# A change to a kernel

A Trainium2 kernel in raw Bass for eight cores. Each change is traced through the code before it is run; then its result is given, and at the end why.

## The inputs

From the reference program:

~~~python
kernel_name = 'mk_sandwich_d1_jaxref_1024_01be95'
def setup_inputs(seed: int = 0):
    np.random.seed(seed)
    _w = jnp.asarray
    def _L0_attn_setup():
        import jax, jax.numpy as jnp
        import numpy as np
        key = jax.random.key(seed)
        k1, k2, k3 = jax.random.split(key, 3)
        N, S, D = (8, 2048, 1024)
        x = jax.random.normal(k1, (N, S, D), dtype=jnp.float32)
        std = np.sqrt(2.0 / D).astype(np.float32)
        w_lhs = jax.random.normal(k2, (1, 1, D), dtype=jnp.float32) * std
        w_rhs = jax.random.normal(k3, (1, 1, D), dtype=jnp.float32) * std
        return {'x': x, 'w_lhs': w_lhs, 'w_rhs': w_rhs}
    _L0_attn_in = _L0_attn_setup()
    def _L0_ffn_setup():
        import jax, jax.numpy as jnp
        import numpy as np
        N_EXPERTS = 8
        TOP_K = 2
        D_MODEL = 1024
        HIDDEN = 4096
        ROUTED_H = 1024
        BATCH, SEQ = (2, 4096)
        key = jax.random.key(seed)
        ks = jax.random.split(key, 8)
        std = 0.02
        return {'x': jax.random.normal(ks[0], (BATCH, SEQ, D_MODEL), dtype=jnp.float32), 'w12': std * jax.random.normal(ks[1], (N_EXPERTS, 2 * ROUTED_H, D_MODEL), dtype=jnp.float32), 'w3': std * jax.random.normal(ks[2], (N_EXPERTS, D_MODEL, ROUTED_H), dtype=jnp.float32), 'shared_w1': std * jax.random.normal(ks[3], (HIDDEN, D_MODEL), dtype=jnp.float32), 'shared_w2': std * jax.random.normal(ks[4], (HIDDEN, D_MODEL), dtype=jnp.float32), 'shared_w3': std * jax.random.normal(ks[5], (D_MODEL, HIDDEN), dtype=jnp.float32), 'router_w': std * jax.random.normal(ks[6], (N_EXPERTS, D_MODEL), dtype=jnp.float32), 'expert_bias': jnp.zeros((N_EXPERTS,), dtype=jnp.float32)}
    _L0_ffn_in = _L0_ffn_setup()
    _d = {
        "L0_attn_x": _L0_attn_in["x"],
        "L0_attn_w_lhs": _L0_attn_in["w_lhs"],
        "L0_attn_w_rhs": _L0_attn_in["w_rhs"],
        "L0_ffn_w12": _L0_ffn_in["w12"],
        "L0_ffn_w3": _L0_ffn_in["w3"],
        "L0_ffn_shared_w1": _L0_ffn_in["shared_w1"],
        "L0_ffn_shared_w2": _L0_ffn_in["shared_w2"],
        "L0_ffn_shared_w3": _L0_ffn_in["shared_w3"],
        "L0_ffn_router_w": _L0_ffn_in["router_w"],
        "L0_ffn_expert_bias": _L0_ffn_in["expert_bias"],
    }
    _x0 = _d["L0_attn_x"]
    _d["L0_attn_x"] = jax.random.normal(jax.random.fold_in(jax.random.key(seed), 1), (8, 2048, 1024), dtype=_x0.dtype)
    del _x0
    return _d
~~~

## The kernel

This version passes the check below. Parts that the changes do not touch are left out, as marked.

~~~python
import numpy as np
import concourse.bass as bass
import concourse.mybir as mybir
from concourse.bass_utils import run_bass_kernel_spmd
F32 = mybir.dt.float32
BF16 = mybir.dt.bfloat16
I32 = mybir.dt.int32
U32 = mybir.dt.uint32
AX = mybir.AxisListType.X
ALU = mybir.AluOpType
ACT = mybir.ActivationFunctionType
P = 128
D = 1024
NCD = D // P
H_SH = 4096
NEXP = 8
RH = 1024
EPS = 1e-5
KB = 1024
NT = 16
T = NT * P
S_PIECES = [3, 3, 3, 3, 3, 3, 3, 3, 3, 3, 2]
UNITS = [[(0, 0), (1, 1)]] + [[(u + 1, (u + 1) % 2)] for u in range(1, 8)] + [[(9, 1), (10, 0)]]
NSU = len(UNITS)
assert sum(S_PIECES) * P == H_SH
DG = D + 2 * NEXP
NB = 16
XS_BLOCKS = NEXP * NB + 2
YS_BLOCKS = 40
NR = 4
NCST = 2 * NR * NEXP + NB + NEXP
def _act_table_idx(nc, set_name):
    from concourse.hw_specs import get_activation_tables
    for idx, name in enumerate(get_activation_tables(nc.m.arch).keys()):
        if name == set_name:
            return idx
    raise KeyError(set_name)
def build_program():
    QB = 512
    NQB = T // QB
    QT_PER_B = QB // P
    nc = bass.Bass("TRN2", target_bir_lowering=False, dynamic_dma_scratch_size=8 * KB)
    x_d = nc.dram_tensor("x", [T, D], F32, kind="ExternalInput").ap()
    wl_d = nc.dram_tensor("wl", [P, NCD], F32, kind="ExternalInput").ap()
    wr_d = nc.dram_tensor("wr", [P, NCD], F32, kind="ExternalInput").ap()
    ws_d = [nc.dram_tensor(f"ws{u}", [P, n * 3 * KB], F32, kind="ExternalInput").ap()
            for u, n in enumerate(S_PIECES)]
    we_d = nc.dram_tensor("we", [2 * NEXP, P, 12 * KB], F32, kind="ExternalInput").ap()
    rwt_d = nc.dram_tensor("rwt", [P, NCD * NEXP], F32, kind="ExternalInput").ap()
    cst_d = nc.dram_tensor("cst", [P, 3 * P + NCST], F32, kind="ExternalInput").ap()
    x2s_d = nc.dram_tensor("x2s", [T, D], F32, kind="Internal").ap()
    xs_d = nc.dram_tensor("xs", [XS_BLOCKS * P, DG // 2], I32, kind="Internal").ap()
    ys_d = nc.dram_tensor("ys", [YS_BLOCKS * P, D], F32, kind="Internal").ap()
    out_d = nc.dram_tensor("out", [T, D], F32, kind="ExternalOutput").ap()
    ARENA_B = 215 * KB
    _arena = nc.alloc_sbuf_tensor("arena0", [P, ARENA_B], mybir.dt.uint8)
    SB_BASE = nc.lookup_mloc(_arena).addr
    def sb_at(name, shape, dtype, off):
        fb = int(np.prod(shape[1:])) * mybir.dt.size(dtype)
        assert 0 <= off and off + fb <= ARENA_B, (name, off)
        return nc.alloc_sbuf_tensor_at(name, shape, dtype, offset=SB_BASE + off)
    a_fm = sb_at("afm", [P, NCD, T], BF16, 0)
    n1_fm = sb_at("n1fm", [P, NCD, T], BF16, 32 * KB)
    n1_tm = [sb_at(f"n1tm{i}", [P, D], BF16, (68 + 2 * i) * KB) for i in range(NT)]
    P_T = [sb_at(f"pt{b}", [P, NT, QB], BF16, (100 + 16 * b) * KB) for b in range(NQB)]
    x_off = [164, 168, 172, 192, 148, 152, 156, 160]
    x_r = [sb_at(f"xr{b}", [P, D], F32, o * KB) for b, o in enumerate(x_off)]
    sq = [sb_at(f"sq{b}", [P, NCD, P], BF16, (176 + 2 * b) * KB) for b in range(2)]
    lnb = [sb_at(f"lnb{b}", [1, 512], F32, o * KB) for b, o in enumerate((180, 182))]
    negb_row = sb_at("negb", [1, T], BF16, 184 * KB)
    zrow = sb_at("zrow", [P, DG // 2], I32, 188 * KB)
    n2_t = sb_at("n2fm", [P, NCD, T], BF16, 0)
    n2_fm = [n2_t[:, c, :] for c in range(NCD)]
    x2t = [sb_at(f"x2t{b}", [P, D], F32, (176 + 4 * b) * KB) for b in range(2)]
    n2_off = [184 * KB, 184 * KB + 2 * DG, 206 * KB] + [100 * KB + 2 * DG * b for b in range(7)]
    n2_buf = [0, 1, 2, 3, 4, 5, 6, 7, 8, 9, 0, 1, 3, 4, 5, 6]
    n2tm = [sb_at(f"n2tm{b}", [P, DG], BF16, o) for b, o in enumerate(n2_off)]
    s_off = [32 * KB, 50 * KB]
    e_off = [68 * KB, 92 * KB]
    s_all = [[sb_at(f"sall_{b}_{n}", [P, n * 3, KB], BF16, s_off[b]) for n in (2, 3)] for b in range(2)]
    s_w12 = [[s_all[b][n - 2][:, 0:2 * n, :].rearrange("p (n k) (c q) -> p n k c q", k=2, q=P)
              for n in (2, 3)] for b in range(2)]
    s_w3 = [[s_all[b][n - 2][:, 2 * n:3 * n, :] for n in (2, 3)] for b in range(2)]
    e_all = [sb_at(f"eall_{h}", [P, 12, KB], BF16, e_off[h]) for h in range(2)]
    e_w12 = [e_all[h][:, 0:8, :].rearrange("p (k c2) (c1 q) -> p k (c2 c1) q", k=2, q=512) for h in range(2)]
    e_w3 = [e_all[h][:, 8:12, :] for h in range(2)]
    acc = [sb_at(f"acc{i}", [P, D], F32, (116 + 4 * i) * KB) for i in range(NT)]
    ffn_off = [180 * KB]
    def sb_ffn(name, shape, dtype):
        o = ffn_off[0]
        ffn_off[0] += (int(np.prod(shape[1:])) * mybir.dt.size(dtype) + 63) // 64 * 64
        return sb_at(name, shape, dtype, o)
    xT = sb_ffn("xT", [P, NCD, P], BF16)
    xst = sb_ffn("xst", [P, DG], BF16)
    G = sb_ffn("G", [P, D], BF16)
    GT = sb_ffn("GT", [P, NCD, P], BF16)
    sg = [sb_ffn(f"sg{b}", [P, 512], F32) for b in range(2)]
    ysb = sb_ffn("ysb", [P, D], F32)
    SG_off = ffn_off[0]
    SG = [[sb_ffn(f"SG{b}_{j}", [P, 512], BF16) for j in range(6)] for b in range(2)]
    SG_end = ffn_off[0]
    rprod, rhot = (sb_at(n, [P, P], F32, (193 * KB + i * 512)) for i, n in enumerate(("rprod", "rhot")))
    NX2 = 4
    x2r = [sb_at(f"x2r{b}", [P, D], F32, (92 + 4 * b) * KB) for b in range(NX2)]
    osb = [sb_at(f"osb{b}", [P, D], F32, (108 + 4 * b) * KB) for b in range(2)]
    pp = SG_off
    def sb_seq(name, shape, dtype):
        nonlocal pp
        t = sb_at(name, shape, dtype, pp)
        fb = int(np.prod(shape[1:])) * mybir.dt.size(dtype)
        pp += (fb + 63) // 64 * 64
        return t
    wlv = sb_seq("wlv", [P, NCD], F32)
    wrv = sb_seq("wrv", [P, NCD], F32)
    wprod = sb_seq("wprod", [P, NCD], F32)
    tinyv = sb_seq("tinyv", [P, 1], F32)
    zf = sb_seq("zf", [P, P], F32)
    mv1 = sb_seq("mv1", [P, 2 * NT], F32)
    ve1, r1, nm1 = (sb_seq(n, [P, NT], F32) for n in ("ve1", "r1", "nm1"))
    assert pp <= 206 * KB and 206 * KB + 2 * DG <= SG_end
    pp = SG_end
    mhalf = sb_seq("mhalf", [P, 1], F32)
    onesb = sb_seq("onesb", [P, P], BF16)
    idnb = sb_seq("idnb", [P, P], BF16)
    ltri = sb_seq("ltri", [P, P], BF16)
    rwt_sb = sb_seq("rwt", [P, NCD, NEXP], BF16)
    RC = NR * NEXP
    csts = sb_seq("csts", [P, NCST], F32)
    biasr, iotaE, thr, base0 = (csts[:, 0:RC], csts[:, RC:2 * RC], csts[:, 2 * RC:2 * RC + NB],
                                csts[:, 2 * RC + NB:NCST])
    sc, vsc, mx8, ixf, E1, E2, tmp, prod = (
        sb_seq(n, [P, RC], F32) for n in ("sc", "vsc", "mx8", "ixf", "E1", "E2", "tmp", "prod"))
    ix8 = sb_seq("ix8", [P, RC], U32)
    M = sb_seq("M", [P, RC], BF16)
    base, cnt8, nb8, inc8, st8, one8, delta = (
        sb_seq(n, [P, NEXP], F32) for n in ("base", "cnt8", "nb8", "inc8", "st8", "one8", "delta"))
    slot = [sb_seq(f"slot{k}", [P, NT], F32) for k in range(2)]
    eF = [sb_seq(f"eF{k}", [P, NT], F32) for k in range(2)]
    idy = [sb_seq(f"idy{k}", [P, NT], U32) for k in range(2)]
    idx = [sb_seq(f"idx{k}", [P, NT], U32) for k in range(2)]
    gate = sb_seq("gate", [P, NEXP], F32)
    gs_i = sb_seq("gs_i", [P, NEXP], I32)
    ge_i = sb_seq("ge_i", [P, NEXP], I32)
    gap_i = sb_seq("gap_i", [P, NEXP], I32)
    shift = sb_seq("shift", [P, NT], F32)
    mvy, mv2 = (sb_seq(n, [P, 2 * NT], F32) for n in ("mvy", "mv2"))
    vey, ry, d2y, ve2, r2, nm2, den = (
        sb_seq(n, [P, NT], F32) for n in ("vey", "ry", "d2y", "ve2", "r2", "nm2", "den"))
    bns = [sb_seq(f"bns{b}", [P, 12], F32) for b in range(2)]
    mv, vpe, rstd, nmr, bnst = mv2, ve2, r2, nm2, bns
    assert pp <= ARENA_B, f"persist overflow {pp}"
    class Ps:
        def __init__(self):
            self.gs = []
        def alloc(self, name, shape, dtype=F32):
            g = nc.psum_tensor(name, shape, dtype)
            h = g.__enter__()
            self.gs.append(g)
            return h
        def close(self):
            for g in reversed(self.gs):
                g.__exit__(None, None, None)
            self.gs = []
# ... lines 164 to 186 left out
    def mksem(name):
        g = nc.semaphore(name)
        h = g.__enter__()
        sem_guards.append(g)
        return h
    names = ("s_c s_w s_cg s_z x20 x21 "
             "pe act dve pool ws0 ws1 we0 we1 "
             "yg0 yg1 yg2 yg3 yk0 yk1 yk2 yk3 xr0 xr1 xr2 xr3 os0 os1 "
             "cr_ha cr_hb cr_h1a cr_h2a cr_h1b cr_h2b cr_sa cr_sb cr_tp cr_gt cr_o cr_of "
             "cr_xp cr_xT cr_xl cr_xf cr_y cr_ys").split()
    names += [f"xl{i}" for i in range(8)]
    names += [f"sct{i}" for i in range(len(n2tm))]
    S = {n: mksem(n) for n in names}
    cnt = {n: 0 for n in names}
    _sem_name = {id(S[n]): n for n in names}
    def inc(s, n=1):
        cnt[_sem_name[id(s)]] += n
        return cnt[_sem_name[id(s)]]
    def cur(s):
        return cnt[_sem_name[id(s)]]
    ops = {"sync": [], "gpsimd": [], "tensor": [], "scalar": [], "vector": []}
    def E(eng, fn, drain=False):
        ops[eng].append((fn, drain))
    def W(eng, s, v):
        E(eng, lambda e, s=s, v=v: e.wait_ge(s, v))
    def dma(eng, out_ap, in_ap, s):
        v = inc(s, 16)
        E(eng, lambda e, o=out_ap, i=in_ap, ss=s: e.dma_start(out=o, in_=i).then_inc(ss, 16))
        return v
    x_tiled = x_d.rearrange("(n p) d -> n p d", p=P)
    x2s_tiled = x2s_d.rearrange("(n p) d -> n p d", p=P)
    xs_z = xs_d.rearrange("(n p) d -> p n d", p=P)
    ys_z = ys_d.rearrange("(n p) (a d) -> p n a d", p=P, d=P)
    out_tiled = out_d.rearrange("(n p) d -> n p d", p=P)
    TBL_LNEXP = _act_table_idx(nc, "natural_log_exp_and_others")
    TBL_SIG = _act_table_idx(nc, "sigmoid_and_others")
    TBL_SILU = _act_table_idx(nc, "silu_and_others")
    def load_table(idx):
        E("scalar", lambda e, idx=idx: e.add_instruction(
            mybir.InstLoadActFuncSet(name=nc.get_next_instruction_name(),
                                     act_func_set_id=idx, ins=[], outs=[])))
    load_table(TBL_LNEXP)
    waited = {}
    def wt(eng, tok):
        if tok is None:
            return
        if tok[0] == "dec":
            E(eng, lambda e: e.wait_ge(S[tok[1]], tok[2]).then_inc(S[tok[1]], -tok[2]))
        elif tok[0] == "peek":
            W(eng, S[tok[1]], tok[2])
        elif waited.get((eng, tok[0]), 0) < tok[1]:
            waited[(eng, tok[0])] = tok[1]
            W(eng, S[tok[0]], tok[1])
    def put(eng, fn, sem, drain=False):
        v = inc(S[sem])
        E(eng, lambda e: fn(e).then_inc(S[sem], 1), drain)
        return (sem, v)
    def give(eng, fn, sem):
        E(eng, lambda e: fn(e).then_inc(S[sem], 1))
    def credit(eng, sem, n=1):
        E(eng, lambda e: e.sem_inc(S[sem], n))
    def mm(out, lhsT, rhs, start, stop):
        return lambda e: e.matmul(out, lhsT, rhs, start=start, stop=stop, skip_group_check=True)
    def load(eng, out, in_, sem):
        return (sem, dma(eng, out, in_, S[sem]))
    def load_s_piece(p):
        n, sl = S_PIECES[p], slot_of[p]
        dma("gpsimd", s_all[sl][n - 2][:, 0:2 * n, :],
            ws_d[p][:, 0:n * 2 * KB].rearrange("p (a b) -> p a b", b=KB), S[f"ws{sl}"])
        dma("gpsimd", s_all[sl][n - 2][:, 2 * n:3 * n, :],
            ws_d[p][:, n * 2 * KB:n * 3 * KB].rearrange("p (a b) -> p a b", b=KB), S[f"ws{sl}"])
        s_loaded[p] = (f"ws{sl}", cur(S[f"ws{sl}"]))
    def load_e_half(k, h):
        for q in range(3):
            dma("gpsimd", e_all[h][:, 4 * q:4 * q + 4, :],
                we_d[2 * k + h, :, 4 * q * KB:(4 * q + 4) * KB].rearrange("p (a b) -> p a b", b=KB),
                S[f"we{h}"])
        e_loaded[(k, h)] = (f"we{h}", cur(S[f"we{h}"]))
    s_loaded, e_loaded = {}, {}
    slot_of = {p: sl for unit in UNITS for p, sl in unit}
    tiles_of = [[(p, sl, j) for p, sl in unit for j in range(S_PIECES[p])] for unit in UNITS]
    def V(fn, drain=True):
        E("vector", fn, drain)
    NXB = len(x_r)
    x_free, x_tok = {}, {}
    def x_load(n, buf):
        wt("sync", x_free.get(buf))
        x_tok[n] = load("sync", x_r[buf][:], x_tiled[n % NT], f"xl{buf}")
    load_table(TBL_LNEXP)
# ... lines 276 to 282 left out
        c_tok = load("sync", t_[:], o_, "s_c")
    for t_, o_ in ((idnb[:], cst_d[:, P:2 * P]), (onesb[:], cst_d[:, 0:P]), (ltri[:], cst_d[:, 2 * P:3 * P]),
                   (rwt_sb[:].rearrange("p c e -> p (c e)"), rwt_d[:, :])):
        cg_tok = load("gpsimd", t_, o_, "s_cg")
    E("vector", lambda e: e.memset(mhalf[:], -0.5))
    E("vector", lambda e: e.memset(tinyv[:], 1e-30))
    E("vector", lambda e: e.memset(zrow[:], 0))
    z_tok = put("vector", lambda e: e.memset(zf[:], 0.0), "dve")
    wt("gpsimd", z_tok)
    wt("scalar", z_tok)
    wt("tensor", cg_tok)
    def moments(src, i, mv_):
        b = i % 2
        V(lambda e: e.bn_stats(bns[b][:, 0:6], src[:, 0:512]), False)
        V(lambda e: e.bn_stats(bns[b][:, 6:12], src[:, 512:1024]))
        V(lambda e: e.bn_aggr(mv_[:, 2 * i:2 * i + 2], bns[b][:]))
    def rsqrt(i, r_, ve_, tok):
        wt("gpsimd", tok)
        return put("gpsimd", lambda e: e.tensor_tensor(r_[:, i:i + 1], ve_[:, i:i + 1], mhalf[:], ALU.pow), "pool")
    r1_tok, n1_tok, tp_tok, n1f_tok, af_tok, sq_tok, brow_tok = {}, {}, {}, {}, {}, {}, {}
    negb_tok, brow_free, lnb_free = {}, {}, {}
# ... lines 304 to 307 left out
    def tile(i):
        return slice(i * P, (i + 1) * P)
    def ln1_stats(i):
        wt("vector", x_tok[i])
        moments(x_r[i % NXB], i, mv1)
        t = put("vector", lambda e: e.tensor_scalar(
            ve1[:, i:i + 1], mv1[:, 2 * i + 1:2 * i + 2], float(EPS), None, ALU.add), "dve")
        r1_tok[i] = rsqrt(i, r1, ve1, t)
    def ln1_apply(i):
        wt("vector", r1_tok[i])
        t = put("vector", lambda e: e.tensor_scalar(
            nm1[:, i:i + 1], mv1[:, 2 * i:2 * i + 1], r1[:, i:i + 1], -1.0, ALU.mult, ALU.mult), "dve")
        wt("scalar", x_tok[i])
        wt("scalar", t)
# ... lines 322 to 325 left out
    def ln1_T(i):
        wt("tensor", n1_tok[i])
        wt("tensor", n1f_tok.get(i - 2))
        for c in range(NCD):
            f = lambda e, c=c: e.transpose(tp[i % 2][:, c, :], n1_tm[i][:, c * P:(c + 1) * P], idnb[:])
            if c == NCD - 1:
                tp_tok[i] = put("tensor", f, "pe")
            else:
                E("tensor", f)
    def ln1_fm(i):
        wt("scalar", tp_tok[i])
        n1f_tok[i] = put("scalar", lambda e: e.activation(n1_fm[:, :, tile(i)], tp[i % 2][:], ACT.Copy), "act")
# ... lines 338 to 370 left out
    def scores(b, it):
        k = ng[0] % 4
        ng[0] += 1
        q = slice(b * QB, (b + 1) * QB)
        wt("tensor", n1f_tok[QT_PER_B * b + QT_PER_B - 1])
        wt("tensor", af_tok[it])
        wt("tensor", stp_free.get(k))
        for c in range(NCD):
            E("tensor", mm(stp[k][:], a_fm[:, c, tile(it)], n1_fm[:, c, q], c == 0, False))
        wt("tensor", negb_tok[b])
        mm_s[0] = put("tensor", mm(stp[k][:], onesb[0:1, :], negb_row[:, q], False, True), "pe")
        to_exp.append((b, it, k, mm_s[0]))
    to_exp = []
    def exps():
        while to_exp:
            exp1(*to_exp.pop(0))
    def exp1(b, it, k, tok):
        wt("scalar", tok)
        exp_tok[b] = stp_free[k] = put("scalar", lambda e: e.activation(P_T[b][:, it, :], stp[k][:], ACT.Exp), "act")
    ready = []
    for s in range(NT + 3):
# ... lines 392 to 407 left out
        for _ in range(2):
            if ready:
                scores(*ready.pop(0))
        if s == NT - 1:
            wt("sync", z_tok)
            for z in range(XS_BLOCKS // 13):
                dma("sync", xs_z[:, z * 13:(z + 1) * 13, :],
                    zrow[:].rearrange("p (o d) -> p o d", o=1).to_broadcast([P, 13, DG // 2]), S["s_z"])
            for z in range(32, YS_BLOCKS):
                dma("sync", ys_z[:, z], zf[:].rearrange("p (a d) -> p a d", a=1).to_broadcast([P, NCD, P]), S["s_z"])
    exps()
    for g in ready:
        scores(*g)
        exps()
    z_done = ("s_z", cur(S["s_z"]))
    av_tok, den_tok, y_free, ry_tok, r2_tok, x2_tok, n2a_tok, tp2_tok, n2_tok, logit_tok = (
        {}, {}, {}, {}, {}, {}, {}, {}, {}, {})
    def av(g):
        b, s = g // QT_PER_B, g % QT_PER_B
        o = g % 2
        wt("tensor", exp_tok[b if g == 0 else NQB - 1])
        wt("tensor", y_free.get(g - 2))
        wt("tensor", brow_free[NQB - 1])
        for it in range(NT):
# ... lines 432 to 436 left out
            if it == NT - 1:
                av_tok[g] = put("tensor", f, "pe")
            else:
                E("tensor", f)
    def y1(g):
        o = g % 2
        s = slice(g, g + 1)
        wt("vector", av_tok[g])
        V(lambda e: e.tensor_copy(den[:, s], denp[o][:]), False)
        moments(avp[o], g, mvy)
        V(lambda e: e.scalar_tensor_tensor(d2y[:, s], den[:, s], float(EPS), den[:, s], ALU.mult, ALU.mult))
        t = put("vector", lambda e: e.tensor_add(vey[:, s], d2y[:, s], mvy[:, 2 * g + 1:2 * g + 2]), "dve")
        ry_tok[g] = rsqrt(g, ry, vey, t)
# ... lines 450 to 502 left out
    RPOS = 128
    def e3(t, n=NEXP):
        return t[:].rearrange("p (i e) -> p i e", e=n)
    def over(t, n):
        return t[:].rearrange("p (o e) -> p o e", o=1).to_broadcast([P, n, NEXP])
# ... lines 508 to 557 left out
    def scatter(i):
        b = n2_buf[i]
        wt("gpsimd", idx_tok[i // NR])
        wt("gpsimd", n2a_tok[i])
        wt("gpsimd", z_done)
        for k in range(2):
            v = inc(S[f"sct{b}"], 16)
            E("gpsimd", lambda e, k=k: e.indirect_dma_start(
                out=xs_d[:, :], out_offset=bass.IndirectOffsetOnAxis(ap=idx[k][:, i:i + 1], axis=0),
                in_=n2tm[b][:].bitcast(I32), in_offset=None).then_inc(S[f"sct{b}"], 16))
        sct[i] = buf_free[b] = (f"sct{b}", v)
    for g in range(4):
# ... lines 570 to 597 left out
    def n2_turn(g):
        if g == NT - 2:
            n2a(NT - 1)
        n2t(g)
        if g == NT - 1:
            for i in range(NT - NR, NT):
                logits(i)
    wt("gpsimd", av_tok[NT - 1])
    load_e_half(0, 0)
    BT, BX = 2, 3
    pair_free = [y_free[NT - 2], y_free[NT - 1]]
    bank_free = [None] * 4
# ... lines 610 to 614 left out
    state = {}
    e_done = {}
    rel = []
    hooks = []
    post = {"u": None}
    def p1(u, tb, j, mid=None):
        pr = grp[0] % 2
        grp[0] += 1
# ... lines 623 to 631 left out
        for k in range(2):
            for c in range(NCD):
                f = mm(hp[pr][k][:], w[:, jl, k, c, :], n2_fm[c][:, q], c == 0, c == NCD - 1)
                if c == NCD - 1:
                    toks.append(put("tensor", f, "pe"))
                else:
                    E("tensor", f)
            if k == 0:
# ... lines 640 to 642 left out
                wt("scalar", toks[0])
                ta = put("scalar", lambda e: e.activation(sg[pr][:], hp[pr][0][:], ACT.Silu), "act")
                for r in rel_act:
                    r(ta)
# ... lines 647 to 651 left out
        wt("vector", SG_free[b])
        tv = put("vector", lambda e: e.tensor_mul(SG[b][j][:], sg[pr][:], hp[pr][1][:]), "dve")
        pair_free[pr] = tv
        last_p1[0] = toks[1]
        if hooks:
            hooks.pop(0)()
        return tv
    rel_act = []
    last_add = [None]
    last_p1 = [None]
    def p2(u, tb, b, ready):
        tiles = tiles_of[u]
        wt("tensor", ready)
        for tt in range(4):
            ti = tb * 4 + tt
            for h in range(2):
                k = banks[bank_i[0] % len(banks)]
                bank_i[0] += 1
                wt("tensor", bank_free[k])
                for j, (piece, sl, jl) in enumerate(tiles):
                    w = s_w3[sl][S_PIECES[piece] - 2]
                    f = mm(ob[k][:], SG[b][j][:, tt * P:(tt + 1) * P], w[:, jl, h * 512:(h + 1) * 512],
                           j == 0, j == len(tiles) - 1)
                    if j == len(tiles) - 1:
                        t = put("tensor", f, "pe")
                    else:
                        E("tensor", f)
                wt("vector", t)
                a = acc[ti][:, h * 512:(h + 1) * 512]
                if u == 0 and ti == NT - 1:
                    wt("vector", x2_tok[NT - 2])
                if u == NSU - 1:
                    wt("vector", yk_tok[ti])
                if u == 0:
                    bank_free[k] = put("vector", lambda e, a=a, k=k: e.tensor_copy(a, ob[k][:]), "dve")
                else:
                    bank_free[k] = put("vector", lambda e, a=a, k=k: e.tensor_add(a, a, ob[k][:]), "dve")
                last_add[0] = bank_free[k]
            if u == NSU - 1:
                final_stats(ti)
        SG_free[b] = t
        return t
    regs = {}
    for eng, et in (("tensor", nc.tensor), ("scalar", nc.scalar), ("vector", nc.vector), ("sync", nc.sync)):
        regs[eng] = [nc.alloc_register(et.engine, f"{n}_{eng}") for n in ("blo", "bhi")]
    def load_regs(eng, lo_ap, hi_ap):
        wt(eng, state["tab"])
        lo, hi = regs[eng]
        E(eng, lambda e: e.reg_load(lo, lo_ap))
        E(eng, lambda e: e.reg_load(hi, hi_ap))
    def loop(eng, body):
# ... lines 703 to 708 left out
        def f(e):
            with e.If_lt(lo, hi):
                with e.Fori(lo, hi) as i:
                    i.min_val, i.max_val = 0, 38
                    reg["i"] = i
                    for fn, dr in inner:
                        fn(e)
                        if dr:
                            e.drain()
        E(eng, f)
    def e_h(half, which):
        for c in range(NCD):
            f = mm(hp[half][which][:], xT[:, c, :], e_w12[half][:, which, c, :], c == 0, c == NCD - 1)
            if c == NCD - 1:
                give("tensor", f, f"cr_h{which + 1}{'ab'[half]}")
            else:
                E("tensor", f)
    def e_T():
        wt("tensor", ("dec", "cr_hb", 1))
        for j in range(NCD):
            f = lambda e, j=j: e.transpose(tps[:, j, :], G[:, j * P:(j + 1) * P], idnb[:])
            if j == NCD - 1:
                give("tensor", f, "cr_tp")
            else:
                E("tensor", f)
    def e_X():
        wt("tensor", ("dec", "cr_xl", 16))
        for c in range(NCD):
            f = lambda e, c=c: e.transpose(xps[:, c, :], xst[:, c * P:(c + 1) * P], idnb[:])
            if c == NCD - 1:
                give("tensor", f, "cr_xp")
            else:
                E("tensor", f)
# ... lines 742 to 752 left out
    def act_h(half):
        wt("scalar", ("dec", f"cr_h1{'ab'[half]}", 1))
        give("scalar", lambda e: e.activation(sg[half][:], hp[half][0][:], ACT.Silu), f"cr_s{'ab'[half]}")
    def act_out():
        wt("scalar", ("dec", "cr_o", 1))
        wt("scalar", ("dec", "cr_ys", 16))
        give("scalar", lambda e: e.activation(ysb[:, 0:512], ob[0][:], ACT.Copy), "cr_y")
        wt("scalar", ("dec", "cr_o", 1))
        give("scalar", lambda e: e.activation(ysb[:, 512:1024], ob[1][:], ACT.Copy), "cr_y")
    def dve_h(half, k):
        ab = "ab"[half]
        wt("vector", ("dec", f"cr_s{ab}", 1))
        wt("vector", ("dec", f"cr_h2{ab}", 1))
        give("vector", lambda e: e.scalar_tensor_tensor(
            G[:, half * 512:(half + 1) * 512], sg[half][:], gate[:, k:k + 1], hp[half][1][:], ALU.mult, ALU.mult),
             f"cr_h{ab}")
    def dve_T():
        wt("vector", ("dec", "cr_tp", 1))
        give("vector", lambda e: e.tensor_copy(GT[:], tps[:]), "cr_gt")
    def dve_X():
        wt("vector", ("dec", "cr_xp", 1))
        V(lambda e: e.drain(), False)
        V(lambda e: e.tensor_copy(gate[:], xst[:, D:DG].bitcast(F32)))
        credit("vector", "cr_xf")
        give("vector", lambda e: e.tensor_copy(xT[:], xps[:]), "cr_xT")
    def expert(k, pending):
        for eng in ("tensor", "scalar", "vector"):
            load_regs(eng, gs_i[0:1, k:k + 1], ge_i[0:1, k:k + 1])
            E(eng, lambda e, eng=eng: e.reg_add(regs[eng][0], regs[eng][0], 1))
        wt("tensor", e_loaded[(k, 0)])
        wt("tensor", ("dec", "cr_xT", 1))
        wt("tensor", pair_free[0])
        e_h(0, 0)
        e_h(0, 1)
        act_h(0)
        dve_h(0, k)
        if pending is not None:
            pending()
        wt("tensor", e_loaded[(k, 1)])
        wt("tensor", pair_free[1])
        e_h(1, 0)
        e_h(1, 1)
        act_h(1)
        dve_h(1, k)
        wt("tensor", bank_free[BX])
        e_X()
        dve_X()
        for b in (BT, 0, 1):
            wt("tensor", bank_free[b])
        credit("tensor", "cr_of")
        def pe_turn(i):
            wt("tensor", ("dec", "cr_xT", 1))
            wt("tensor", ("dec", "cr_ha", 1))
            e_h(0, 0)
            e_T()
            e_h(0, 1)
            e_h(1, 0)
            e_h(1, 1)
            e_X()
            e_S2()
        def act_turn(i):
            act_h(0)
            act_h(1)
            act_out()
        def dve_turn(i):
            dve_T()
            dve_h(0, k)
            dve_h(1, k)
            dve_X()
        loop("tensor", pe_turn)
        loop("scalar", act_turn)
        loop("vector", dve_turn)
        pair_free[0], pair_free[1] = ("dec", "cr_ha", 1), None
        bank_free[0], bank_free[1] = ("dec", "cr_of", 1), None
        bank_free[BT], bank_free[BX] = None, ("peek", "cr_xT", 1)
        grp[0] = 0
        bank_i[0] = 0
    def expert_mid():
        e_T()
        dve_T()
    def expert_end(k):
        e_S2()
        act_out()
        rel.append(lambda t: e_done.__setitem__(k, t))
        rel_act.append(lambda t: e_done.__setitem__((k, "act"), t))
    def r_last():
        load_table(TBL_SIG)
        route_a(NT // NR - 1)
        load_table(TBL_SILU)
        credit("scalar", "cr_ys", 16)
    def r_blocks():
        bank_free[BT] = pos_free[NT // NR - 1]
        bank_free[BX] = n2_tok[NT - 1]
        V(lambda e: e.drain(), False)
        V(lambda e: e.tensor_sub(cnt8[:], base[:], base0))
        V(lambda e: e.tensor_tensor(
            rprod[:].rearrange("p (e k) -> p e k", k=NB),
            cnt8[:].rearrange("p (e o) -> p e o", o=1).to_broadcast([P, NEXP, NB]),
            thr.rearrange("p (o k) -> p o k", o=1).to_broadcast([P, NEXP, NB]), ALU.is_gt))
        V(lambda e: e.reduce_sum(nb8[:], rprod[:].rearrange("p (e k) -> p e k", k=NB), axis=AX))
        V(lambda e: e.tensor_scalar(nb8[:], nb8[:], 1.0, None, ALU.max), False)
        V(lambda e: e.memset(one8[:], 1.0))
        V(lambda e: e.tensor_tensor_scan(inc8[:], one8[:], nb8[:], 0.0, ALU.mult, ALU.add), False)
        V(lambda e: e.tensor_scalar(gap_i[:], nb8[:], -1.0, float(NB), ALU.mult, ALU.add))
        V(lambda e: e.tensor_sub(st8[:], inc8[:], nb8[:]), False)
        V(lambda e: e.tensor_copy(ge_i[:], inc8[:]))
        state["tab"] = put("vector", lambda e: e.tensor_copy(gs_i[:], st8[:]), "dve", drain=True)
    def r_out():
        V(lambda e: e.scalar_tensor_tensor(delta[:], st8[:], float(P), base0, ALU.mult, ALU.subtract))
        for k in range(2):
            V(lambda e, k=k: e.tensor_tensor(
                e3(rhot), iotaE[:, 0:NEXP].rearrange("p (o e) -> p o e", o=1).to_broadcast([P, NT, NEXP]),
                eF[k][:].rearrange("p (i o) -> p i o", o=1).to_broadcast([P, NT, NEXP]), ALU.is_equal))
            V(lambda e: e.tensor_tensor(e3(rprod), e3(rhot), over(delta, NT), ALU.mult))
            V(lambda e: e.reduce_sum(vpe[:], e3(rprod), axis=AX))
            state["idy"] = put("vector", lambda e, k=k: e.tensor_add(idy[k][:], vpe[:], slot[k][:]), "dve", drain=True)
    def blocks_begin():
        for b in buf_free:
            wt("sync", buf_free[b])
        load_regs("sync", gs_i[0:1, 0:1], ge_i[0:1, NEXP - 1:NEXP])
        ends = [nc.alloc_register(nc.sync.engine, f"end{k}") for k in range(NEXP - 1)]
        gaps = [nc.alloc_register(nc.sync.engine, f"gap{k}") for k in range(NEXP - 1)]
        row, past = (nc.alloc_register(nc.sync.engine, n) for n in ("row", "past"))
        for k in range(NEXP - 1):
            E("sync", lambda e, k=k: e.reg_load(ends[k], ge_i[0:1, k:k + 1]))
            E("sync", lambda e, k=k: e.reg_load(gaps[k], gap_i[0:1, k:k + 1]))
        def place(e):
            e.reg_mov(row, ahead)
            for k in range(NEXP - 1):
                e.reg_alu(past, ahead, ends[k], op=ALU.is_ge)
                e.reg_alu(past, past, gaps[k], op=ALU.mult)
                e.reg_add(row, row, past)
        def rows(e):
            r = e.snap(row, min_val=0, max_val=XS_BLOCKS - 1)
            e.dma_start(out=xst[:].bitcast(I32), in_=xs_d[bass.ts(r, P), :]).then_inc(S["cr_xl"], 16)
        ahead = nc.alloc_register(nc.sync.engine, "ahead")
        E("sync", lambda e: e.dma_start(out=xst[:].bitcast(I32), in_=xs_d[0:P, :]).then_inc(S["cr_xl"], 16))
        E("sync", lambda e: e.reg_mov(ahead, 1))
        E("sync", place)
        wt("sync", ("dec", "cr_xf", 1))
        E("sync", rows)
        def sp_turn(i):
            E("sync", lambda e: e.reg_add(ahead, ahead, 1))
            E("sync", place)
            wt("sync", ("dec", "cr_xf", 1))
            E("sync", rows)
            wt("sync", ("dec", "cr_y", 2))
            credit("sync", "cr_of")
            E("sync", lambda e: e.dma_start(out=ys_d[bass.ts(i(), P), :], in_=ysb[:]).then_inc(S["cr_ys"], 16))
        loop("sync", sp_turn)
    def then(*fs):
        def f():
            for g, a in fs:
                g(*a)
        return f
    def e0_load():
        for b in buf_free:
            wt("gpsimd", buf_free[b])
        load_e_half(0, 1)
    hooks += [then((n2_turn, (NT - 2,)), (route_b, (2,)), (scatter, (8,))),
              then((n2_turn, (NT - 1,)), (scatter, (9,))),
              then((r_last, ()), (scatter, (10,))),
              then((ranks, (3,)), (scatter, (11,))),
              then((route_b, (3,)), (r_blocks, ()), (scatter, (12,))),
              then((r_out, ()), (scatter, (13,))),
              then((scatter, (14,)), (scatter, (15,)), (blocks_begin, ()), (e0_load, ()))]
    yk_tok = {}
    def gathers():
        wt("gpsimd", e_done[(NEXP - 1, "act")])
        wt("gpsimd", ("peek", "cr_ys", 16))
        wt("gpsimd", e_done[NEXP - 1])
        wt("gpsimd", last_add[0])
        first = {}
        def gather(i, k):
            s = f"{'yg' if k == 0 else 'yk'}{i % 4}"
            v = inc(S[s], 16)
            E("gpsimd", lambda e: e.indirect_dma_start(
                out=acc[i][:], out_offset=None, in_=ys_d[:, :],
                in_offset=bass.IndirectOffsetOnAxis(ap=idy[k][:, i:i + 1], axis=0),
                compute_op=ALU.add).then_inc(S[s], 16))
            return (s, v)
        for i in range(NT + 2):
            if i < NT:
                first[i] = gather(i, 0)
            if i >= 2:
                wt("gpsimd", first[i - 2])
                wt("gpsimd", yk_tok.get(i - 6))
                yk_tok[i - 2] = gather(i - 2, 1)
    def final_stats(i):
        b = i % 2
        a = acc[i]
        V(lambda e: e.drain(), False)
        V(lambda e: e.bn_stats(bnst[b][:, 0:6], a[:, 0:512]), False)
        V(lambda e: e.bn_stats(bnst[b][:, 6:12], a[:, 512:1024]))
        V(lambda e: e.bn_aggr(mv[:, 2 * i:2 * i + 2], bnst[b][:]))
        t = put("vector", lambda e: e.tensor_scalar(
            vpe[:, i:i + 1], mv[:, 2 * i + 1:2 * i + 2], float(EPS), None, ALU.add), "dve")
        wt("gpsimd", t)
        state[("rstd", i)] = put("gpsimd", lambda e: e.tensor_tensor(
            rstd[:, i:i + 1], vpe[:, i:i + 1], mhalf[:], ALU.pow), "pool")
        if i > 0:
            final_out(i - 1)
        if i == NT - 1:
            final_out(i)
    def x2_load(i):
        if i < NX2:
            wt("sync", e_done[NEXP - 1])
        wt("sync", state.get(("add", i - NX2)))
        state[("x2", i)] = load("sync", x2r[i % NX2][:], x2s_tiled[i, :, :], f"xr{i % NX2}")
    def final_out(i):
        b = i % 2
        wt("vector", state[("rstd", i)])
        V(lambda e: e.tensor_scalar(nmr[:, i:i + 1], mv[:, 2 * i:2 * i + 1], -1.0, None, ALU.mult))
        t = put("vector", lambda e: e.scalar_tensor_tensor(
            nmr[:, i:i + 1], nmr[:, i:i + 1], rstd[:, i:i + 1], shift[:, i:i + 1], ALU.mult, ALU.add), "dve")
        wt("scalar", t)
        wt("scalar", state.get(("out", i - 2)))
        t = put("scalar", lambda e: e.activation(osb[b][:], acc[i][:], ACT.Identity,
                                                 bias=nmr[:, i:i + 1], scale=rstd[:, i:i + 1]), "act")
        wt("gpsimd", t)
        wt("gpsimd", state[("x2", i)])
        state[("add", i)] = put("gpsimd", lambda e: e.tensor_tensor(
            osb[b][:], osb[b][:], x2r[i % NX2][:], ALU.add), "pool")
        wt("sync", state[("add", i)])
        state[("out", i)] = load("sync", out_tiled[i, :, :], osb[b][:], f"os{b}")
        if i + NX2 < NT:
            x2_load(i + NX2)
    pending = None
    for u in range(NSU):
        nt = len(tiles_of[u])
        for tb in range(4):
            b = nblk[0] % 2
            for j in range(nt):
                k = u - 1 if j == 0 and tb == 0 and u >= 1 else None
                before_e0 = u == 0 and tb == 3 and j == nt - 1
                if before_e0:
                    wt("tensor", bank_free[BX])
                    e_X()
                tok = p1(u, tb, j, None if k is None else expert_mid)
                if before_e0:
                    dve_X()
                if k is not None:
                    expert_end(k)
                    if k + 1 < NEXP:
                        state["next_e"] = k + 1
                elif state.get("next_e") is not None:
                    k = state.pop("next_e")
                    wt("gpsimd", e_done[k - 1])
                    load_e_half(k, 0)
                    load_e_half(k, 1)
                    load_s_piece(UNITS[u + 1][0][0])
                if j == min(1, tb) and pending is not None:
                    pending()
                    pending = None
                if u == NEXP and tb == 0 and j == 1:
                    gathers()
                    for i in range(NX2):
                        x2_load(i)
            def pend(u=u, tb=tb, b=b, tok=tok):
                t = p2(u, tb, b, tok)
                if tb == 3 and u == 0:
                    wt("gpsimd", t)
                    load_s_piece(UNITS[1][0][0])
                if tb == 3 and u == NSU - 2:
                    wt("gpsimd", t)
                    load_s_piece(UNITS[-1][1][0])
            pending = pend
            nblk[0] += 1
        if u == 0:
            banks[:] = [0, 1, 2, 3]
        if u < NEXP:
            expert(u, pending)
            pending = None
    pending()
    for i in (NT - 2, NT - 1):
        wt("sync", state[("out", i)])
    with nc.Block() as block:
        def emit(eng, name):
            for f, dr in ops[name]:
                f(eng)
                if dr:
                    eng.drain()
        @block.sync
        def _(eng):
            emit(eng, "sync")
        @block.gpsimd
        def _(eng):
            emit(eng, "gpsimd")
        @block.tensor
        def _(eng):
            emit(eng, "tensor")
        @block.scalar
        def _(eng):
            emit(eng, "scalar")
        @block.vector
        def _(eng):
            emit(eng, "vector")
    for g in reversed(sem_guards):
        g.__exit__(None, None, None)
    return nc
def _tiles(w12, w3, n):
    a = w12.reshape(2, n, P, NCD, P).transpose(4, 1, 0, 3, 2).reshape(P, n * 2 * D)
    b = w3.T.reshape(n, P, D).transpose(1, 0, 2).reshape(P, n * D)
    return np.ascontiguousarray(np.concatenate([a, b], axis=1))
def _prep_inputs(L0_attn_x, L0_attn_w_lhs, L0_attn_w_rhs, L0_ffn_w12, L0_ffn_w3,
# ... lines 1058 to 1080 left out
    bias = np.tile(f(L0_ffn_expert_bias).reshape(1, NEXP), (P, NR))
    ones = np.ones((P, P), np.float32)
    iota = np.tile(np.arange(NEXP, dtype=np.float32), (P, NR))
    thr = np.tile(np.arange(NB, dtype=np.float32) * P, (P, 1))
    base = np.tile(np.arange(NEXP, dtype=np.float32) * (NB * P), (P, 1))
# ... lines 1086 to 1092 left out
def kernel(L0_attn_x, L0_attn_w_lhs, L0_attn_w_rhs, L0_ffn_w12, L0_ffn_w3,
           L0_ffn_shared_w1, L0_ffn_shared_w2, L0_ffn_shared_w3,
           L0_ffn_router_w, L0_ffn_expert_bias):
    in_maps = _prep_inputs(L0_attn_x, L0_attn_w_lhs, L0_attn_w_rhs, L0_ffn_w12,
                           L0_ffn_w3, L0_ffn_shared_w1, L0_ffn_shared_w2,
                           L0_ffn_shared_w3, L0_ffn_router_w, L0_ffn_expert_bias)
    nc = build_program()
    res = run_bass_kernel_spmd(nc, in_maps, core_ids=list(range(len(in_maps))))
    return np.stack([np.asarray(r["out"], dtype=np.float32) for r in res.results])
~~~

## The check

Each version is built for the chip and then run in the instruction-level simulator with its race detector on. The run must end, and the outputs must be finite and agree with the reference within bounds. A version can fail by a data race, a semaphore race, a deadlock, NaN or inf, wrong values, a read of memory that it has not written, or a refusal by the build. The simulator fills memory that was never written with NaN and refuses most reads of bytes that still belong to an earlier tile.

## Change 1, to the kernel above

~~~diff
--- before.py
+++ after.py
@@ -20,7 +20,8 @@
 NT = 16
 T = NT * P
 S_PIECES = [3, 3, 3, 3, 3, 3, 3, 3, 3, 3, 2]
-UNITS = [[(0, 0), (1, 1)]] + [[(u + 1, (u + 1) % 2)] for u in range(1, 8)] + [[(9, 1), (10, 0)]]
+UNITS = [[(u, u % 2)] for u in range(9)] + [[(9, 1), (10, 0)]]
+NPRE = 2
 NSU = len(UNITS)
 assert sum(S_PIECES) * P == H_SH
 DG = D + 2 * NEXP
@@ -72,7 +73,7 @@
     n2_t = sb_at("n2fm", [P, NCD, T], BF16, 0)
     n2_fm = [n2_t[:, c, :] for c in range(NCD)]
     x2t = [sb_at(f"x2t{b}", [P, D], F32, (176 + 4 * b) * KB) for b in range(2)]
-    n2_off = [184 * KB, 184 * KB + 2 * DG, 206 * KB] + [100 * KB + 2 * DG * b for b in range(7)]
+    n2_off = [184 * KB, 184 * KB + 2 * DG, 204 * KB] + [100 * KB + 2 * DG * b for b in range(7)]
     n2_buf = [0, 1, 2, 3, 4, 5, 6, 7, 8, 9, 0, 1, 3, 4, 5, 6]
     n2tm = [sb_at(f"n2tm{b}", [P, DG], BF16, o) for b, o in enumerate(n2_off)]
     s_off = [32 * KB, 50 * KB]
@@ -97,12 +98,12 @@
     sg = [sb_ffn(f"sg{b}", [P, 512], F32) for b in range(2)]
     ysb = sb_ffn("ysb", [P, D], F32)
     SG_off = ffn_off[0]
-    SG = [[sb_ffn(f"SG{b}_{j}", [P, 512], BF16) for j in range(6)] for b in range(2)]
+    SG = [[sb_ffn(f"SG{b}_{j}", [P, 512], BF16) for j in range(5)] for b in range(2)]
     SG_end = ffn_off[0]
     rprod, rhot = (sb_at(n, [P, P], F32, (193 * KB + i * 512)) for i, n in enumerate(("rprod", "rhot")))
-    NX2 = 4
-    x2r = [sb_at(f"x2r{b}", [P, D], F32, (92 + 4 * b) * KB) for b in range(NX2)]
-    osb = [sb_at(f"osb{b}", [P, D], F32, (108 + 4 * b) * KB) for b in range(2)]
+    NX2 = 8
+    x2r = [sb_at(f"x2r{b}", [P, D], F32, (68 + 4 * b) * KB) for b in range(NX2)]
+    osb = [sb_at(f"osb{b}", [P, D], F32, (100 + 4 * b) * KB) for b in range(4)]
     pp = SG_off
     def sb_seq(name, shape, dtype):
         nonlocal pp
@@ -114,10 +115,9 @@
     wrv = sb_seq("wrv", [P, NCD], F32)
     wprod = sb_seq("wprod", [P, NCD], F32)
     tinyv = sb_seq("tinyv", [P, 1], F32)
-    zf = sb_seq("zf", [P, P], F32)
     mv1 = sb_seq("mv1", [P, 2 * NT], F32)
     ve1, r1, nm1 = (sb_seq(n, [P, NT], F32) for n in ("ve1", "r1", "nm1"))
-    assert pp <= 206 * KB and 206 * KB + 2 * DG <= SG_end
+    assert pp <= 204 * KB and 204 * KB + 2 * DG <= SG_end
     pp = SG_end
     mhalf = sb_seq("mhalf", [P, 1], F32)
     onesb = sb_seq("onesb", [P, P], BF16)
@@ -136,6 +136,7 @@
         sb_seq(n, [P, NEXP], F32) for n in ("base", "cnt8", "nb8", "inc8", "st8", "one8", "delta"))
     slot = [sb_seq(f"slot{k}", [P, NT], F32) for k in range(2)]
     eF = [sb_seq(f"eF{k}", [P, NT], F32) for k in range(2)]
+    ysl = [sb_seq(f"ysl{k}", [P, NT], F32) for k in range(2)]
     idy = [sb_seq(f"idy{k}", [P, NT], U32) for k in range(2)]
     idx = [sb_seq(f"idx{k}", [P, NT], U32) for k in range(2)]
     gate = sb_seq("gate", [P, NEXP], F32)
@@ -191,7 +192,7 @@
         return h
     names = ("s_c s_w s_cg s_z x20 x21 "
              "pe act dve pool ws0 ws1 we0 we1 "
-             "yg0 yg1 yg2 yg3 yk0 yk1 yk2 yk3 xr0 xr1 xr2 xr3 os0 os1 "
+             "ya0 ya1 ya2 ya3 yk0 yk1 yk2 yk3 xr0 xr1 xr2 xr3 xr4 xr5 xr6 xr7 os0 os1 os2 os3 "
              "cr_ha cr_hb cr_h1a cr_h2a cr_h1b cr_h2b cr_sa cr_sb cr_tp cr_gt cr_o cr_of "
              "cr_xp cr_xT cr_xl cr_xf cr_y cr_ys").split()
     names += [f"xl{i}" for i in range(8)]
@@ -216,7 +217,7 @@
     x_tiled = x_d.rearrange("(n p) d -> n p d", p=P)
     x2s_tiled = x2s_d.rearrange("(n p) d -> n p d", p=P)
     xs_z = xs_d.rearrange("(n p) d -> p n d", p=P)
-    ys_z = ys_d.rearrange("(n p) (a d) -> p n a d", p=P, d=P)
+    ys_z = ys_d.rearrange("(n p) (a d) -> p n a d", p=P, d=512)
     out_tiled = out_d.rearrange("(n p) d -> n p d", p=P)
     TBL_LNEXP = _act_table_idx(nc, "natural_log_exp_and_others")
     TBL_SIG = _act_table_idx(nc, "sigmoid_and_others")
@@ -286,8 +287,7 @@
         cg_tok = load("gpsimd", t_, o_, "s_cg")
     E("vector", lambda e: e.memset(mhalf[:], -0.5))
     E("vector", lambda e: e.memset(tinyv[:], 1e-30))
-    E("vector", lambda e: e.memset(zrow[:], 0))
-    z_tok = put("vector", lambda e: e.memset(zf[:], 0.0), "dve")
+    z_tok = put("vector", lambda e: e.memset(zrow[:], 0), "dve")
     wt("gpsimd", z_tok)
     wt("scalar", z_tok)
     wt("tensor", cg_tok)
@@ -413,8 +413,9 @@
             for z in range(XS_BLOCKS // 13):
                 dma("sync", xs_z[:, z * 13:(z + 1) * 13, :],
                     zrow[:].rearrange("p (o d) -> p o d", o=1).to_broadcast([P, 13, DG // 2]), S["s_z"])
-            for z in range(32, YS_BLOCKS):
-                dma("sync", ys_z[:, z], zf[:].rearrange("p (a d) -> p a d", a=1).to_broadcast([P, NCD, P]), S["s_z"])
+            for z in range(24, YS_BLOCKS):
+                dma("sync", ys_z[:, z], zrow[:, 0:512].bitcast(F32).rearrange("p (a d) -> p a d", a=1).to_broadcast([P, 2, 512]),
+                    S["s_z"])
     exps()
     for g in ready:
         scores(*g)
@@ -657,7 +658,7 @@
             hooks.pop(0)()
         return tv
     rel_act = []
-    last_add = [None]
+    add_tok = {}
     last_p1 = [None]
     def p2(u, tb, b, ready):
         tiles = tiles_of[u]
@@ -686,8 +687,10 @@
                     bank_free[k] = put("vector", lambda e, a=a, k=k: e.tensor_copy(a, ob[k][:]), "dve")
                 else:
                     bank_free[k] = put("vector", lambda e, a=a, k=k: e.tensor_add(a, a, ob[k][:]), "dve")
-                last_add[0] = bank_free[k]
-            if u == NSU - 1:
+                add_tok[(u, ti)] = bank_free[k]
+            if u == NSU - 1 and tb < 3:
+                hooks.append(lambda ti=ti: final_stats(ti))
+            elif u == NSU - 1:
                 final_stats(ti)
         SG_free[b] = t
         return t
@@ -865,7 +868,10 @@
                 eF[k][:].rearrange("p (i o) -> p i o", o=1).to_broadcast([P, NT, NEXP]), ALU.is_equal))
             V(lambda e: e.tensor_tensor(e3(rprod), e3(rhot), over(delta, NT), ALU.mult))
             V(lambda e: e.reduce_sum(vpe[:], e3(rprod), axis=AX))
-            state["idy"] = put("vector", lambda e, k=k: e.tensor_add(idy[k][:], vpe[:], slot[k][:]), "dve", drain=True)
+            V(lambda e, k=k: e.tensor_add(ysl[k][:], vpe[:], slot[k][:]))
+        for k, op in enumerate((ALU.min, ALU.max)):
+            state["idy"] = put("vector", lambda e, k=k, op=op: e.tensor_tensor(
+                idy[k][:], ysl[0][:], ysl[1][:], op), "dve")
     def blocks_begin():
         for b in buf_free:
             wt("sync", buf_free[b])
@@ -909,6 +915,9 @@
         for b in buf_free:
             wt("gpsimd", buf_free[b])
         load_e_half(0, 1)
+    def next_s_load():
+        wt("gpsimd", state["slot"])
+        load_s_piece(UNITS[NPRE][0][0])
     hooks += [then((n2_turn, (NT - 2,)), (route_b, (2,)), (scatter, (8,))),
               then((n2_turn, (NT - 1,)), (scatter, (9,))),
               then((r_last, ()), (scatter, (10,))),
@@ -916,28 +925,32 @@
               then((route_b, (3,)), (r_blocks, ()), (scatter, (12,))),
               then((r_out, ()), (scatter, (13,))),
               then((scatter, (14,)), (scatter, (15,)), (blocks_begin, ()), (e0_load, ()))]
-    yk_tok = {}
-    def gathers():
-        wt("gpsimd", e_done[(NEXP - 1, "act")])
-        wt("gpsimd", ("peek", "cr_ys", 16))
-        wt("gpsimd", e_done[NEXP - 1])
-        wt("gpsimd", last_add[0])
-        first = {}
-        def gather(i, k):
-            s = f"{'yg' if k == 0 else 'yk'}{i % 4}"
-            v = inc(S[s], 16)
-            E("gpsimd", lambda e: e.indirect_dma_start(
-                out=acc[i][:], out_offset=None, in_=ys_d[:, :],
-                in_offset=bass.IndirectOffsetOnAxis(ap=idy[k][:, i:i + 1], axis=0),
-                compute_op=ALU.add).then_inc(S[s], 16))
-            return (s, v)
-        for i in range(NT + 2):
-            if i < NT:
-                first[i] = gather(i, 0)
-            if i >= 2:
-                wt("gpsimd", first[i - 2])
-                wt("gpsimd", yk_tok.get(i - 6))
-                yk_tok[i - 2] = gather(i - 2, 1)
+    hooks += [then() for _ in range(6)] + [next_s_load]
+    ya_tok, yk_tok = {}, {}
+    def gather(i, k):
+        s = f"{'ya' if k == 0 else 'yk'}{i % 4}"
+        v = inc(S[s], 16)
+        E("gpsimd", lambda e: e.indirect_dma_start(
+            out=acc[i][:], out_offset=None, in_=ys_d[:, :],
+            in_offset=bass.IndirectOffsetOnAxis(ap=idy[k][:, i:i + 1], axis=0),
+            compute_op=ALU.add).then_inc(S[s], 16))
+        return (s, v)
+    def gather_lower(i):
+        if i == 0:
+            wt("gpsimd", state["idy"])
+            wt("gpsimd", e_done[(NEXP - 2, "act")])
+            wt("gpsimd", ("peek", "cr_ys", 16))
+        wt("gpsimd", add_tok[(NSU - 2, i)])
+        wt("gpsimd", ya_tok.get(i - 4))
+        ya_tok[i] = gather(i, 0)
+    def gather_upper(i):
+        if i == 0:
+            wt("gpsimd", e_done[(NEXP - 1, "act")])
+            wt("gpsimd", ("peek", "cr_ys", 16))
+            wt("gpsimd", e_done[NEXP - 1])
+        wt("gpsimd", ya_tok[i])
+        wt("gpsimd", yk_tok.get(i - 4))
+        yk_tok[i] = gather(i, 1)
     def final_stats(i):
         b = i % 2
         a = acc[i]
@@ -957,16 +970,17 @@
     def x2_load(i):
         if i < NX2:
             wt("sync", e_done[NEXP - 1])
+            wt("sync", yk_tok[i])
         wt("sync", state.get(("add", i - NX2)))
         state[("x2", i)] = load("sync", x2r[i % NX2][:], x2s_tiled[i, :, :], f"xr{i % NX2}")
     def final_out(i):
-        b = i % 2
+        b = i % 4
         wt("vector", state[("rstd", i)])
         V(lambda e: e.tensor_scalar(nmr[:, i:i + 1], mv[:, 2 * i:2 * i + 1], -1.0, None, ALU.mult))
         t = put("vector", lambda e: e.scalar_tensor_tensor(
             nmr[:, i:i + 1], nmr[:, i:i + 1], rstd[:, i:i + 1], shift[:, i:i + 1], ALU.mult, ALU.add), "dve")
         wt("scalar", t)
-        wt("scalar", state.get(("out", i - 2)))
+        wt("scalar", state.get(("out", i - 4)))
         t = put("scalar", lambda e: e.activation(osb[b][:], acc[i][:], ACT.Identity,
                                                  bias=nmr[:, i:i + 1], scale=rstd[:, i:i + 1]), "act")
         wt("gpsimd", t)
@@ -983,8 +997,8 @@
         for tb in range(4):
             b = nblk[0] % 2
             for j in range(nt):
-                k = u - 1 if j == 0 and tb == 0 and u >= 1 else None
-                before_e0 = u == 0 and tb == 3 and j == nt - 1
+                k = u - NPRE if j == 0 and tb == 0 and u >= NPRE else None
+                before_e0 = u == NPRE - 1 and tb == 3 and j == nt - 1
                 if before_e0:
                     wt("tensor", bank_free[BX])
                     e_X()
@@ -1004,27 +1018,34 @@
                 if j == min(1, tb) and pending is not None:
                     pending()
                     pending = None
-                if u == NEXP and tb == 0 and j == 1:
-                    gathers()
+                    if u == NSU - 2 and tb > 0:
+                        for i in range(4 * tb - 4, 4 * tb):
+                            gather_lower(i)
+                if u == NSU - 1 and tb == 0 and j == 1:
+                    for i in range(NT):
+                        gather_upper(i)
                     for i in range(NX2):
                         x2_load(i)
             def pend(u=u, tb=tb, b=b, tok=tok):
                 t = p2(u, tb, b, tok)
-                if tb == 3 and u == 0:
-                    wt("gpsimd", t)
-                    load_s_piece(UNITS[1][0][0])
+                if tb == 3 and u < NPRE - 1:
+                    state["slot"] = t
                 if tb == 3 and u == NSU - 2:
+                    for i in range(12, 16):
+                        gather_lower(i)
                     wt("gpsimd", t)
                     load_s_piece(UNITS[-1][1][0])
             pending = pend
             nblk[0] += 1
-        if u == 0:
+        if u == NPRE - 1:
             banks[:] = [0, 1, 2, 3]
-        if u < NEXP:
-            expert(u, pending)
+        if u >= NPRE - 1 and u < NSU - 1:
+            expert(u - NPRE + 1, pending)
             pending = None
+    while hooks:
+        hooks.pop(0)()
     pending()
-    for i in (NT - 2, NT - 1):
+    for i in range(NT - 4, NT):
         wt("sync", state[("out", i)])
     with nc.Block() as block:
         def emit(eng, name):
~~~

### Trace

1. The diff, hunk by hunk.
- `UNITS` becomes ten units: unit u<9 is piece u in slot u%2, unit 9 is pieces 9 and 10. `NPRE = 2`.
- `n2tm[2]` moves to 204 KB. `SG` has 5 tiles per side. `NX2 = 8`, `x2r` at 68 KB, four `osb` at 100 KB. `zf` goes, `ysl` comes.
- Semaphores `ya*`, `xr4..7`, `os2/3` are added. `ys_z` splits rows as 2x512, and zeros for ys blocks 24..39 now come from `zrow`.
- `last_add` becomes `add_tok[(u, ti)]`. Last-unit `final_stats` goes through `hooks` for tb<3.
- `r_out` makes `idy[0]` the min and `idy[1]` the max of the two slots.
- `next_s_load` is the 14th hook. `gathers` is split into `gather_lower` (unit 8) and `gather_upper` (unit 9).
- `x2_load` waits on `yk_tok`. `final_out` rotates by 4.
- Experts start after unit 1.

2. Layout in bytes. From 184320: xT to 186368, xst to 188480 (2112 reserved), G to 190528, GT to 192576, sg to 196672, ysb to 200768 = SG_off. Ten SG tiles end at 211008. `n2tm[2]` covers 208896..210976, so the assert `204 * KB + 2 * DG <= SG_end` holds. The early vectors need 64*4+128+3*64 = 576 bytes, ending at 201344, below 208896. Persistent data starts 2048 bytes earlier and gains 128 for `ysl`; it fits. The last unit has 3+2 = 5 tiles, so `SG[b][4]` is the highest index used.

3. Is `n2tm[2]` still protected from SG? `SG[1][2]` is 207936..208960 and shares 64 bytes with it, first written at unit 0, tb 1, j 2. Before, the first shared tile was `SG[1][3]`. `wt("vector", SG_free[b])` precedes every SG write, but its initial value is in omitted lines. This stays unproven either way and carries no verdict.

4. Zero fill. `zrow[:, 0:512]` as F32 is 512 values, broadcast to [P,2,512], matching `ys_z[:, z]`. `z_tok` is now the zrow memset itself, and sync waits it. `z_done` takes the final `s_z` count of 10+16 = 26 DMAs. Expert stores to ys follow: scatters wait `z_done`, sync waits every `buf_free` before its block loop. Closed.

5. Shared pieces. Hook 14 runs in p1 call 14, unit 1 tb 0 j 1. The unit-0 tb-3 `pend` ran after call 13 (`j == min(1,tb)` = 0), so `state["slot"]` exists. Piece 2 goes to slot 0 after unit 0's last matmul. At u=2, j=1, expert 1 and piece 3 (slot 1) load after `e_done[0]`, a token later than unit 1's p2. At u=8, piece 9 loads to slot 1; piece 10 goes to slot 0 after unit 8's last p2. The first loading of pieces 0 and 1 is in omitted lines.

6. Hooks against p2 in unit 0. The first `pend` now runs after call 5, with hooks 6 and 7 pending. It writes acc[0..3] at 116..132 KB; the n2tm row ends at 100 KB + 14560 bytes, under 115 KB. `before_e0` moves to unit 1 tb 3 j 2, call 24, long after `blocks_begin` in hook 7. `banks` widens only after unit 1, so bank BX stays free of p2 for `e_X`. Closed.

7. Routing indices. `ysl[k]` is written with a drain. Min and max then read both, and `state["idy"]` holds the later of the two tokens. The lower slot belongs to the lower-numbered of two distinct experts, hence at most expert 6. All its rows are stored once expert 6's last block has landed. The values are right if that point is truly waited for.

8. acc order. `gather_lower(i)` waits `add_tok[(8, i)]`. For tb=1..3, i = 0..3, 4..7, 8..11, each after its p2; 12..15 come in the last `pend`. `gather_upper(i)` waits `ya_tok[i]`, and unit 9's adds wait `yk_tok[ti]`. The two accumulates of one acc tile are therefore separated by a completion wait, as the Trainium skill's DMA page demands for accumulating DMAs. `ya` and `yk` reuse waits for i-4. Closed.

9. Who satisfies the wait for expert 6's final store? `gather_lower(0)` has `wt("gpsimd", e_done[(NEXP - 2, "act")])`, then `("peek", "cr_ys", 16)`. `act_out` does `("dec", "cr_ys", 16)`, writes ysb and raises `cr_y`; sync then stores ysb with `cr_ys` += 16. After expert 6's `act_out` the value is 0, the store raises it to 16, and gpsimd should see it there.
The previous code peeked only after expert 7's last `act_out`, when no decrement was left. Here expert 7 follows: its scalar loop runs `act_out` and takes the same 16 back to 0, and later stores raise it again.

10. Is that decrement ordered after the gpsimd peek? Scalar in expert 7 waits `cr_o`, from the tensor engine. Tensor waits `e_loaded[(7,0)]` and `e_loaded[(7,1)]`, issued by gpsimd at unit 8 tb 0 j 1, before the peek at tb 1. Piece 10, issued after it, is first needed in unit 9. Vector in unit 8 waits no `ya` token, and `yk_tok` is waited only under `u == NSU - 1`. Sync waits `cr_xf` and `cr_y`. No printed edge leads from the peek to the decrement. If gpsimd is late, the peek can miss expert 6's increment and be met by one from expert 7's stores. It would not hang, since the last store leaves 16 standing, and expert 6's data would also have landed. But the same wait can be met by different increments, and a decrement is unordered with it.

11. ys under the early gather. `in_=ys_d[:, :]` names all of ys while expert 7's `ys_d[bass.ts(i(), P), :]` stores can be in flight. By step 7 the real rows are disjoint. If the whole operand counted, the pair would be unordered data accesses. Whether it does is not shown, so this is secondary.

12. The tail. In unit 9, `pend(0)` at tb 1 j 1 appends four `final_stats`; they pop at j 2,3,4 and tb 2 j 0. The same holds for the next four; at tb 3 three pop, and `while hooks` drains the last before `pending()`. Order 0..15 holds, so `final_out(i - 1)` finds its states. `x2r` reuse waits `add` at i-8, and `osb` waits `out` at i-4. `x2r` covers 68..100 KB and `osb` 100..116 KB, both old expert weights. Sync waits `e_done[7]`, and scalar inherits it through `yk_tok` and vector. No cycle appears.

13. Weighing. Layout, piece loading, hooks, accumulation and tail hold where printed. The one structural fault is in step 9: a shared credit semaphore peeked by gpsimd while scalar may decrement it. It is met in unit 8 and expert 7, before any output. The usual timing gives correct values, so the forecast depends on the race detector objecting to the order. A data race over ys is second. The forecast is a semaphore race on `cr_ys`.

Verdict before the run: it fails with a semaphore race (chance of passing: 40 in 100).

### Result

The version failed with a semaphore race.

~~~text
SemaphoreRace: Activation (I-8375) decrements semaphore 151:cr_ys from 16 to 0 and is not ordered after Pool (I-811)'s wait for it >= 16, which this update can make false again: on hardware the wait may pass before that, after it, or never.
~~~

## Trying a fix

Steps 9 and 10 found this fault: Pool's I-811 is the `("peek", "cr_ys", 16)` in `gather_lower(0)`, and Activation's I-8375 is an expert 7 `act_out` decrement. Waiting for the last four `ya_tok` before expert 7's loop orders it, and covers step 11's `ys_d` stores.

~~~diff
--- before.py
+++ after.py
@@ -824,4 +824,7 @@
             dve_X()
         loop("tensor", pe_turn)
+        if k == NEXP - 1:
+            for i in range(NT - 4, NT):
+                wt("scalar", ya_tok[i])
         loop("scalar", act_turn)
         loop("vector", dve_turn)
~~~

The four counts follow the peek in Pool order and cover all 16 lower gathers, so expert 7's decrements and stores come after them. `pending()` has set the tokens by then, and those gathers need only unit 8's adds and expert 6's store, so no cycle should form. The lower gathers still precede the upper ones. What remains is a fault hidden further on, in the tail or in the early slot and SG reuse. Chance of passing: 77 in 100.

The patched version passed the check.

The run confirms that the `ya_tok` waits order the `cr_ys` pair; it was not run on a chip. It does not show step 11's pair needed order. The patch cures, but adds more order than the semaphore needs: `ya_tok[0]` alone follows the peek and would order the decrements after it. Waiting for the last four gives up overlap of the last lower gathers with expert 7's scalar loop. "need only unit 8's adds and expert 6's store" is false: they also wait for `state["idy"]` and earlier `ya_tok`.

## Why change 1 failed

The rule comes from the message: a wait must be ordered against a decrement that can make it false again. Before the change, the only peek on `cr_ys` came after the last expert's last `act_out`, so no decrement followed it.

By the code, a late Pool would be met by a later store's 16, with expert 6's rows landed by then, and the last store leaves 16 standing. Harm on a chip is therefore not shown, though the message says the wait may pass "never".

The trace in hindsight. The forecast before the first run was right: step 9 found the pair and step 10 decided it, by finding no edge from the peek to the decrement. Step 11's concern, gathers over all of ys beside expert 7's stores, was not reported in the failing run, and the patched version orders those accesses. Steps 3 and 5 left omitted lines open.

To carry over. When a peek on a credit semaphore is moved ahead of further decrements by another engine, look for an edge from the peek to the next decrement, direct or through other engines. Without one, make the decrementing engine wait for a signal raised after the peek, such as a token that only rises, or let it do the wait itself and hand such a signal on.
